# A change to a kernel

A Trainium2 kernel in Tile. Each change is traced through the code before it is run; then its result is given, and at the end why.

## The inputs

The reference program's inputs, by name, type and shape:

~~~text
r_token_idx: int32 [16384, 32]
r_mh1_idx: int32 [16384, 20]
r_mh2_idx: int32 [16384, 20]
r_mh3_idx: int32 [16384, 20]
r_oh1_idx: int32 [16384]
r_oh2_idx: int32 [16384]
r_oh3_idx: int32 [16384]
r_oh4_idx: int32 [16384]
L0_rec_word_emb: float32 [50000, 300]
L0_rec_emb_mh1: float32 [1000, 64]
L0_rec_emb_mh2: float32 [5000, 64]
L0_rec_emb_mh3: float32 [10000, 64]
L0_rec_emb_oh1: float32 [100, 64]
L0_rec_emb_oh2: float32 [50, 64]
L0_rec_emb_oh3: float32 [20, 64]
L0_rec_emb_oh4: float32 [1000, 64]
L0_rec_wide_mh1: float32 [1000, 1]
L0_rec_wide_mh2: float32 [5000, 1]
L0_rec_wide_mh3: float32 [10000, 1]
L0_rec_wide_oh1: float32 [100, 1]
L0_rec_wide_oh2: float32 [50, 1]
L0_rec_wide_oh3: float32 [20, 1]
L0_rec_wide_oh4: float32 [1000, 1]
L0_rec_W1: float32 [748, 1024]
L0_rec_b1: float32 [1024]
L0_rec_W2: float32 [1024, 512]
L0_rec_b2: float32 [512]
L0_rec_W3: float32 [512, 256]
L0_rec_b3: float32 [256]
L0_rec_Wd: float32 [256, 1]
L0_rec_bd: float32 [1]
~~~

## The kernel

This version passes the check below.

~~~python
from contextlib import ExitStack
import concourse.bass as bass
import concourse.tile as tile
from concourse import mybir
from concourse.masks import make_identity
from concourse._compat import with_exitstack
F32 = mybir.dt.float32
BF16 = mybir.dt.bfloat16
FP8 = mybir.dt.float8e3
I32 = mybir.dt.int32
U32 = mybir.dt.uint32
AF = mybir.ActivationFunctionType
ALU = mybir.AluOpType
AX = mybir.AxisListType
P = 128
N_TOK, TOK_D = 32, 300
N_MH, EMB = 20, 64
ROW = EMB + 1
D1, D2, D3 = 1024, 512, 256
TOK_GROUP = 2
TOK_LAG = 3
BLOCK = 512
HALF = P // 2
N_SMALL = 3 * N_MH + 4
ONEHOT = 6
STEPS = -(-HALF // ONEHOT)
LULL = 12
SMALL = ("o4", "e1", "e2", "e3", "o1", "o2", "o3")
WIDE_IN_FRONT = ("mh1", "mh3", "oh2")
G_COLS = TOK_D + 7 * ROW
IDX_MH = N_TOK
IDX_COLS = N_TOK + N_SMALL
@with_exitstack
def kernel_body(
    ctx: ExitStack,
    tc: tile.TileContext,
    idx: bass.AP,
    word: bass.AP,
    mh1: bass.AP,
    mh2: bass.AP,
    mh3: bass.AP,
    oh1: bass.AP,
    oh2: bass.AP,
    oh3: bass.AP,
    oh4: bass.AP,
    w1: bass.AP,
    b1: bass.AP,
    w2: bass.AP,
    b2: bass.AP,
    w3: bass.AP,
    b3: bass.AP,
    wd: bass.AP,
    bd: bass.AP,
    out: bass.AP,
):
    nc = tc.nc
    B = out.shape[0]
    NSUB = BLOCK // P
    M1, M2, M3 = D1 // P, D2 // P, D3 // P
    tables = {"o4": oh4, "e1": mh1, "e2": mh2, "e3": mh3, "o1": oh1, "o2": oh2, "o3": oh3}
    slices, n_h = {}, 0
    for f in SMALL:
        n = -(-tables[f].shape[0] // P)
        slices[f] = (n_h, n_h + n)
        n_h += n
    tokp = ctx.enter_context(tc.tile_pool(name="tok", bufs=2 * TOK_LAG))
    const = ctx.enter_context(tc.tile_pool(name="const", bufs=1))
    idxp = ctx.enter_context(tc.tile_pool(name="idx", bufs=2))
    keyp = ctx.enter_context(tc.tile_pool(name="keys", bufs=1))
    scp = ctx.enter_context(tc.tile_pool(name="sc", bufs=2))
    ohp = ctx.enter_context(tc.tile_pool(name="onehot", bufs=2))
    cp = ctx.enter_context(tc.tile_pool(name="counts", bufs=2))
    gp = ctx.enter_context(tc.tile_pool(name="g", bufs=NSUB + 1))
    wp = ctx.enter_context(tc.tile_pool(name="wide", bufs=2 * NSUB))
    xp = ctx.enter_context(tc.tile_pool(name="x", bufs=1))
    ps_h = ctx.enter_context(tc.tile_pool(name="ps_h", bufs=2, space=bass.MemoryType.PSUM))
    ps_c = ctx.enter_context(tc.tile_pool(name="ps_c", bufs=1, space=bass.MemoryType.PSUM))
    ps_g = ctx.enter_context(tc.tile_pool(name="ps_g", bufs=2, space=bass.MemoryType.PSUM))
    chunk_rows = [
        [(0, 128)],
        [(128, 256)],
        [(256, 300), (684, 748)],
        [(300, 428)],
        [(428, 556)],
        [(556, 684)],
    ]
    chunk_k = [sum(b - a for a, b in rows) for rows in chunk_rows]
    NK = len(chunk_rows)
    ident = const.tile([P, P], F32, name="ident")
    make_identity(nc, ident)
    ident_bf = const.tile([P, P], BF16, name="ident_bf")
    nc.vector.tensor_copy(ident_bf, ident)
    scale = const.tile([P, NK], F32, name="scale")
    nc.vector.memset(scale, 1.0)
    nc.vector.memset(scale[:, 0:2], 1.0 / N_TOK)
    nc.vector.memset(scale[0 : TOK_D - 256, 2:3], 1.0 / N_TOK)
    nc.vector.memset(scale[:, 3:4], 1.0 / N_MH)
    nc.vector.memset(scale[0:EMB, 4:5], 1.0 / N_MH)
    iota_i = const.tile([P, n_h], I32, name="iota_i")
    nc.gpsimd.iota(iota_i, pattern=[[1, n_h]], base=0, channel_multiplier=0)
    iota = const.tile([P, n_h], BF16, name="iota")
    nc.vector.tensor_copy(iota, iota_i)
    first = const.tile([P, 2, N_SMALL], I32, name="first")
    lookups = [("e1", N_MH), ("e2", N_MH), ("e3", N_MH), ("o1", 1), ("o2", 1), ("o3", 1), ("o4", 1)]
    at = 0
    for f, n in lookups:
        nc.vector.memset(first[:, :, at : at + n], slices[f][0])
        at += n
    terms = const.tile([P, n_h, 3 * ROW], BF16, name="terms")
    PART, CHUNK = n_h // 3, n_h // 6
    def load_tables(part0, tag):
        raw = xp.tile([P, PART, ROW], F32, name="raw", tag=tag)
        for f in SMALL:
            table, (h0, h1) = tables[f], slices[f]
            full, rest = divmod(table.shape[0], P)
            a, b = max(h0, part0), min(h0 + full, part0 + PART)
            if a < b:
                nc.sync.dma_start(
                    out=raw[:, a - part0 : b - part0, :],
                    in_=table[(a - h0) * P : (b - h0) * P, :].rearrange("(h p) d -> p h d", p=P),
                )
            if rest and part0 <= h0 + full < part0 + PART:
                nc.vector.memset(raw[:, h0 + full - part0, :], 0.0)
                nc.sync.dma_start(out=raw[0:rest, h0 + full - part0, :], in_=table[full * P :, :])
        return raw
    def convert_tables():
        tags = ("even", "odd")
        raws = [load_tables(k * PART, tags[k]) for k in range(2)]
        yield
        for part in range(n_h // PART):
            raw = raws[part]
            for a in range(0, PART, CHUNK):
                rows = raw[:, a : a + CHUNK, :]
                for c in range(3):
                    at = part * PART + a
                    term = terms[:, at : at + CHUNK, c * ROW : (c + 1) * ROW]
                    scale = 2.0 if c == 0 else 1.0
                    nc.scalar.activation(term, rows, AF.Copy, scale=scale)
                    if c < 2:
                        nc.vector.scalar_tensor_tensor(
                            rows, rows, scale, term, op0=ALU.mult, op1=ALU.subtract
                        )
                yield
            if part + 2 < n_h // PART:
                raws.append(load_tables((part + 2) * PART, tags[part % 2]))
    w1_sb = const.tile([P, NK, D1], F32, name="w1_sb")
    w2_sb = const.tile([P, M1, D2], F32, name="w2_sb")
    w3_sb = const.tile([P, M2, D3], F32, name="w3_sb")
    wd_sb = const.tile([P, M3], F32, name="wd_sb")
    b1_sb = const.tile([P, M1], F32, name="b1_sb")
    b2_sb = const.tile([P, M2], F32, name="b2_sb")
    b3_sb = const.tile([P, M3], F32, name="b3_sb")
    bd_sb = const.tile([1, 1], F32, name="bd_sb")
    def load_weights():
        for k, rows in enumerate(chunk_rows):
            at = 0
            for a, b in rows:
                nc.sync.dma_start(out=w1_sb[at : at + b - a, k, :], in_=w1[a:b, :])
                at += b - a
        nc.sync.dma_start(out=w2_sb, in_=w2.rearrange("(k p) m -> p k m", p=P))
        nc.sync.dma_start(out=w3_sb, in_=w3.rearrange("(k p) m -> p k m", p=P))
        for sb, dram in ((wd_sb, wd), (b1_sb, b1), (b2_sb, b2), (b3_sb, b3), (bd_sb, bd)):
            nc.sync.dma_start(out=sb, in_=dram)
    under_way = []
    def add_up(rows, g, first):
        a, b, n = rows[:, 0:TOK_D], rows[:, TOK_D : 2 * TOK_D], TOK_D
        if first:
            nc.vector.tensor_add(g[:, 0:n], a, b)
        else:
            nc.vector.tensor_add(a, a, b)
            nc.vector.tensor_add(g[:, 0:n], g[:, 0:n], a)
    def tokens(g, it):
        for q in range(N_TOK // TOK_GROUP):
            rows = tokp.tile([P, TOK_GROUP * TOK_D], F32, name="tok_rows")
            for t in range(TOK_GROUP):
                j = q * TOK_GROUP + t
                nc.gpsimd.indirect_dma_start(
                    out=rows[:, t * TOK_D : (t + 1) * TOK_D],
                    out_offset=None,
                    in_=word,
                    in_offset=bass.IndirectOffsetOnAxis(ap=it[:, j : j + 1], axis=0),
                )
            under_way.append((rows, g, q))
            if len(under_way) > TOK_LAG:
                rows, to, old_q = under_way.pop(0)
                add_up(rows, to, old_q == 0)
            yield 1
    def last_tokens():
        for rows, g, q in under_way:
            add_up(rows, g, q == 0)
    def load_indices(blk):
        b0 = blk * BLOCK
        it = idxp.tile([P, NSUB, N_TOK], I32, name="it")
        nc.sync.dma_start(
            out=it, in_=idx[b0 : b0 + BLOCK, 0:N_TOK].rearrange("(s p) c -> p s c", p=P)
        )
        ix = keyp.tile([P, NSUB // 2, 2, N_SMALL], I32, name="ix")
        for s in range(NSUB):
            nc.sync.dma_start(
                out=ix[(s % 2) * HALF : (s % 2 + 1) * HALF, s // 2],
                in_=idx[b0 + s * P : b0 + (s + 1) * P, IDX_MH:IDX_COLS].rearrange(
                    "(f p) c -> p f c", p=HALF
                ),
            )
        return it, ix
    def lookup_keys(ix):
        pairs = NSUB // 2
        low = keyp.tile([P, pairs, 2, N_SMALL], I32, name="low")
        nc.vector.tensor_single_scalar(low, ix, P - 1, op=ALU.bitwise_and)
        nc.vector.tensor_single_scalar(ix, ix, 7, op=ALU.logical_shift_right)
        keys = keyp.tile([P, pairs, 2, 2 * N_SMALL], BF16, name="keys")
        for r in range(pairs):
            view = keys[:, r].rearrange("p w (f c) -> p w f c", f=2)
            nc.vector.tensor_copy(view[:, 0], low[:, r])
            nc.vector.tensor_add(view[:, 1], ix[:, r], first)
        pk = ps_h.tile([P, pairs, 2, P], BF16, name="pk", tag="ph")
        for r in range(pairs):
            for w in range(2):
                nc.tensor.transpose(pk[:, r, w, :], keys[:, r, w, :], ident_bf)
        sc = scp.tile([P, pairs, 2, 2, HALF, 2], BF16, name="sc")
        n = pairs * 2 * P
        nc.vector.tensor_copy(
            sc.rearrange("p r w t b d -> p (r w t b) d"),
            pk.rearrange("p r w b -> p (r w b)").unsqueeze(2).to_broadcast([P, n, 2]),
        )
        return sc
    def one_hots(sc, s, i):
        b = i * ONEHOT
        rows = min(ONEHOT, HALF - b)
        row1 = ohp.tile([P, ONEHOT, P], BF16, name="row1")
        slice1 = ohp.tile([P, ONEHOT, n_h], BF16, name="slice1")
        for w, (one, n) in enumerate(((row1, P), (slice1, n_h))):
            shape = [P, rows, n // 2, 2]
            nc.vector.tensor_tensor(
                one[:, 0:rows, :].rearrange("p i (n d) -> p i n d", d=2),
                iota[:, 0:n].rearrange("p (n d) -> p n d", d=2).unsqueeze(1).to_broadcast(shape),
                sc[:, s // 2, w, s % 2, b : b + rows, :].unsqueeze(2).to_broadcast(shape),
                ALU.is_equal,
            )
        return row1, slice1
    def counts(cnt, hot, i):
        b = i * ONEHOT
        rows = min(ONEHOT, HALF - b)
        n = rows // 2
        pc = ps_c.tile([P, 2, 2, 512], F32, name="pc")
        for k in range(rows):
            for f in range(2):
                half = slice(f * HALF, (f + 1) * HALF)
                at = k % n * n_h
                nc.tensor.matmul(
                    pc[:, f, k // n, at : at + n_h],
                    hot[0][half, k, :],
                    hot[1][half, k, :],
                    start=True,
                    stop=True,
                )
        nc.scalar.activation(
            cnt[:, :, b : b + rows, :].rearrange("l f (g k) h -> l f g (k h)", g=2),
            pc[:, :, :, 0 : n * n_h],
            AF.Copy,
            scale=0.5,
            saturate=True,
        )
    def small_sums(g, cnt):
        by_slice = cnt.rearrange("l f p h -> l (f p) h")
        for i in (0, 2, 6, 4):
            pair = SMALL[i : i + 2]
            pg = ps_g.tile([P, 2, 3 * ROW], F32, name="pg")
            for j, f in enumerate(pair):
                h0, h1 = slices[f]
                for h in range(h0, h1):
                    nc.tensor.matmul(
                        pg[:, j, :], by_slice[:, :, h], terms[:, h, :], start=(h == h0), stop=(h == h1 - 1)
                    )
                    if h < h1 - 1:
                        yield 1
            at = TOK_D + i * ROW
            n = len(pair)
            nc.vector.tensor_reduce(
                g[:, at : at + n * ROW].rearrange("p (f d) -> p f d", f=n),
                pg[:, 0:n, :].rearrange("p f (c d) -> p f d c", c=3),
                AX.X,
                ALU.add,
            )
            yield n if i != 6 else n + LULL
    def wide_term(g):
        wide = wp.tile([P, 1], F32, name="wide")
        at = TOK_D + EMB
        nc.vector.tensor_reduce(
            wide,
            g[:, at : at + 6 * ROW].rearrange("p (c d) -> p c d", d=2 * ROW)[:, :, 0:2],
            AX.XY,
            ALU.add,
        )
        nc.vector.tensor_add(wide, wide, g[:, G_COLS - 1 : G_COLS])
        return wide
    def chunk(g, k):
        if k < 2:
            return g[:, k * P : (k + 1) * P]
        if k == 2:
            return g[:, 2 * P : TOK_D + EMB]
        at = TOK_D + (1 + 2 * (k - 3)) * ROW + 1
        return g[:, at : at + 2 * EMB]
    def transposed(gs):
        n = len(gs) * P
        x = xp.tile([P, NK, BLOCK], F32, name="x", tag="even")
        for k in range(NK):
            kk = chunk_k[k]
            pt = ps_h.tile([P, BLOCK], F32, name="pt", tag="ph")
            for s, g in enumerate(gs):
                nc.tensor.transpose(pt[:kk, s * P : (s + 1) * P], chunk(g, k), ident)
            nc.vector.tensor_scalar(
                x[:kk, k, 0:n], pt[:kk, 0:n], scale[:kk, k : k + 1], None, ALU.mult
            )
        return x
    def layer(dst, weights, bias, src, kks, n_out, n):
        for m in range(n_out):
            ph = ps_h.tile([P, BLOCK], F32, name="ph", tag="ph")
            for k, kk in enumerate(kks):
                nc.tensor.matmul(
                    ph[:, 0:n],
                    weights[:kk, k, m * P : (m + 1) * P],
                    src[:kk, k, 0:n],
                    start=(k == 0),
                    stop=(k == len(kks) - 1),
                )
                if k < len(kks) - 1:
                    yield 1
            nc.scalar.activation(dst[:, m, 0:n], ph[:, 0:n], AF.Relu, bias=bias[:, m : m + 1])
            yield 1
    def mlp(b0, x, wides):
        n = len(wides) * P
        h1 = xp.tile([P, M1, BLOCK], F32, name="h1", tag="odd")
        yield from layer(h1, w1_sb, b1_sb, x, chunk_k, M1, n)
        h2 = xp.tile([P, M2, BLOCK], F32, name="h2", tag="even")
        yield from layer(h2, w2_sb, b2_sb, h1, [P] * M1, M2, n)
        h3 = xp.tile([P, M3 + 1, BLOCK], F32, name="h3", tag="odd")
        yield from layer(h3, w3_sb, b3_sb, h2, [P] * M2, M3, n)
        po = ps_h.tile([1, BLOCK], F32, name="po", tag="ph")
        for k in range(M3):
            nc.tensor.matmul(
                po[:, 0:n], wd_sb[:, k : k + 1], h3[:, k, 0:n], start=(k == 0), stop=False
            )
        for s, wide in enumerate(wides):
            nc.tensor.matmul(
                po[:, s * P : (s + 1) * P], wide, ident, start=False, stop=(s == len(wides) - 1)
            )
        y = h3[0:1, M3, 0:n]
        nc.scalar.activation(y, po[:, 0:n], AF.Sigmoid, bias=bd_sb)
        nc.sync.dma_start(out=out[b0 : b0 + n, :].rearrange("n o -> o n"), in_=y)
        yield M3
    class Paced:
        def __init__(self, gen, size, n):
            self.gen, self.size, self.n = gen, size, n
            self.done = self.part = 0
        def go(self):
            self.part += 1
            while self.done * self.n < self.size * self.part:
                work = next(self.gen, None)
                if work is None:
                    return
                self.done += work
        def finish(self):
            for _ in self.gen:
                pass
    tiles = B // P
    mlp_size = NK * M1 + M1 * M2 + M2 * M3 + M3
    ctx.enter_context(tc.manual_schedule())
    sizes = [NSUB] * (tiles // NSUB - 1) + [NSUB - 2, 1, 1]
    it, ix = load_indices(0)
    tables_on_chip = convert_tables()
    next(tables_on_chip)
    sc = lookup_keys(ix)
    hot = one_hots(sc, 0, 0)
    gs, wides, layers, before, b0 = [], [], None, None, 0
    for t in range(tiles + 1):
        s = t % NSUB
        sums = None
        if before:
            sums = Paced(small_sums(*before), n_h + LULL, STEPS)
        if t < tiles:
            if s == 0 and t:
                it, sc = next_it, next_sc
            g = gp.tile([P, G_COLS], F32, name="g")
            cnt = cp.tile([P, 2, HALF, n_h], FP8, name="cnt", tag="counts")
            toks = Paced(tokens(g, it[:, s, :].bitcast(U32)), N_TOK // TOK_GROUP, STEPS)
        else:
            last_tokens()
        for i in range(STEPS):
            if t < tiles:
                hot_now = hot
                if s == 1 and i == 0 and t + NSUB < tiles:
                    next_it, ix = load_indices(t // NSUB + 1)
                if s == 2 and i == 0 and t + NSUB < tiles + 1:
                    next_sc = lookup_keys(ix)
                if i < STEPS - 1:
                    hot = one_hots(sc, s, i + 1)
                elif t + 1 < tiles:
                    hot = one_hots(next_sc if s == NSUB - 1 else sc, (s + 1) % NSUB, 0)
                counts(cnt, hot_now, i)
                if t == 0 and i % 3:
                    next(tables_on_chip, None)
                if t == 0 and i == STEPS - 1:
                    load_weights()
                toks.go()
            if sums:
                sums.go()
            if layers:
                layers.go()
        if before:
            sums.finish()
            gs.append(before[0])
            wides.append(wide_term(before[0]))
        before = (g, cnt) if t < tiles else None
        if t == 0:
            for _ in tables_on_chip:
                pass
        if len(gs) == sizes[0]:
            if layers:
                layers.finish()
            steps = STEPS * (sizes[1] if len(sizes) > 1 else 1)
            layers = Paced(mlp(b0, transposed(gs), wides), mlp_size, steps)
            b0 += len(gs) * P
            gs, wides, sizes = [], [], sizes[1:]
    layers.finish()
def kernel(**inputs):
    import numpy as np
    import concourse.bacc as bacc
    from concourse.bass_utils import run_bass_kernel_spmd
    a = {k: np.asarray(v) for k, v in inputs.items()}
    def w(name):
        return a["L0_rec_" + name]
    batch = a["r_token_idx"].shape[0]
    indices = [a["r_token_idx"], a["r_mh1_idx"], a["r_mh2_idx"], a["r_mh3_idx"]]
    indices += [a[f"r_oh{i}_idx"][:, None] for i in (1, 2, 3, 4)]
    laid = {"idx": np.concatenate(indices, axis=1), "word_emb": w("word_emb")}
    for t in ("mh1", "mh2", "mh3", "oh1", "oh2", "oh3", "oh4"):
        row = [w("emb_" + t), w("wide_" + t)]
        laid[t] = np.concatenate(row[::-1] if t in WIDE_IN_FRONT else row, axis=1)
    for i in (1, 2, 3):
        laid[f"W{i}"] = w(f"W{i}")
        laid[f"b{i}"] = w(f"b{i}").reshape(-1, P).T
    laid["Wd"] = w("Wd").reshape(-1, P).T
    laid["bd"] = w("bd").reshape(1, 1)
    nc = bacc.Bacc("TRN2", target_bir_lowering=False, num_devices=1)
    arrays, args = {}, []
    for name, x in laid.items():
        x = np.ascontiguousarray(x)
        arrays[f"in_{name}_dram"] = x
        args.append(
            nc.dram_tensor(
                f"in_{name}_dram", x.shape, mybir.dt.from_np(x.dtype), kind="ExternalInput"
            ).ap()
        )
    args.append(nc.dram_tensor("out_0_dram", (batch, 1), F32, kind="ExternalOutput").ap())
    with tile.TileContext(nc) as tc:
        kernel_body(tc, *args)
    r = run_bass_kernel_spmd(nc, [arrays], core_ids=[0])
    return r.results[0]["out_0_dram"]
~~~

## The check

Each version is built for the chip and then run in the instruction-level simulator with its race detector on. The run must end, and the outputs must be finite and agree with the reference within bounds. A version can fail by a data race, a semaphore race, a deadlock, NaN or inf, wrong values, a read of memory that it has not written, or a refusal by the build. The simulator fills memory that was never written with NaN and refuses most reads of bytes that still belong to an earlier tile. Tile gives a tile its slot at its first write; tiles of one tag take their slots in the order in which the code first writes them, while other ready work may be reordered; a deadlock over slots is found when the kernel is built. The race detector takes semaphore waits and drains, with what follows from them, as order. Queue order serves between TensorE's matmuls and transposes, except in the row-tile case below; on another engine it does not order a compute instruction's write after an earlier compute instruction's read, whatever the distance. It also counts as data races, when nothing orders them, two engines on one PSUM bank and 32-partition quadrant, reads included; two matmuls from different row tiles of one tiling mode into one bank and quadrant; and two Pool instructions in which different Q7 cores both read or both write the same 16 partitions, the cores being counted from each operand's start partition. A wait on an engine's compute instruction covers its earlier compute instructions. Most reads of SBUF or PSUM bytes last written under another tensor's name are refused, padding included.

## Change 1, to the kernel above

~~~diff
--- before.py
+++ after.py
@@ -17,14 +17,16 @@
 N_MH, EMB = 20, 64
 ROW = EMB + 1
 D1, D2, D3 = 1024, 512, 256
-TOK_GROUP = 2
-TOK_LAG = 3
+TOK_GROUP = 4
+TOK_LAG = 1
+TOK_RING = 3
 BLOCK = 512
 HALF = P // 2
 N_SMALL = 3 * N_MH + 4
 ONEHOT = 6
 STEPS = -(-HALF // ONEHOT)
 LULL = 12
+CHUNK_WORK = 2
 SMALL = ("o4", "e1", "e2", "e3", "o1", "o2", "o3")
 WIDE_IN_FRONT = ("mh1", "mh3", "oh2")
 G_COLS = TOK_D + 7 * ROW
@@ -63,7 +65,7 @@
         n = -(-tables[f].shape[0] // P)
         slices[f] = (n_h, n_h + n)
         n_h += n
-    tokp = ctx.enter_context(tc.tile_pool(name="tok", bufs=2 * TOK_LAG))
+    tokp = ctx.enter_context(tc.tile_pool(name="tok", bufs=1))
     const = ctx.enter_context(tc.tile_pool(name="const", bufs=1))
     idxp = ctx.enter_context(tc.tile_pool(name="idx", bufs=2))
     keyp = ctx.enter_context(tc.tile_pool(name="keys", bufs=1))
@@ -96,7 +98,7 @@
     nc.vector.memset(scale[0 : TOK_D - 256, 2:3], 1.0 / N_TOK)
     nc.vector.memset(scale[:, 3:4], 1.0 / N_MH)
     nc.vector.memset(scale[0:EMB, 4:5], 1.0 / N_MH)
-    iota_i = const.tile([P, n_h], I32, name="iota_i")
+    iota_i = keyp.tile([P, n_h], I32, name="iota_i", tag="low")
     nc.gpsimd.iota(iota_i, pattern=[[1, n_h]], base=0, channel_multiplier=0)
     iota = const.tile([P, n_h], BF16, name="iota")
     nc.vector.tensor_copy(iota, iota_i)
@@ -161,33 +163,35 @@
         nc.sync.dma_start(out=w3_sb, in_=w3.rearrange("(k p) m -> p k m", p=P))
         for sb, dram in ((wd_sb, wd), (b1_sb, b1), (b2_sb, b2), (b3_sb, b3), (bd_sb, bd)):
             nc.sync.dma_start(out=sb, in_=dram)
+    GROUP_ROWS = 1 + TOK_GROUP
+    ring = tokp.tile([P, TOK_RING * GROUP_ROWS, TOK_D], F32, name="ring")
+    n_groups = N_TOK // TOK_GROUP
     under_way = []
-    def add_up(rows, g, first):
-        a, b, n = rows[:, 0:TOK_D], rows[:, TOK_D : 2 * TOK_D], TOK_D
-        if first:
-            nc.vector.tensor_add(g[:, 0:n], a, b)
-        else:
-            nc.vector.tensor_add(a, a, b)
-            nc.vector.tensor_add(g[:, 0:n], g[:, 0:n], a)
-    def tokens(g, it):
-        for q in range(N_TOK // TOK_GROUP):
-            rows = tokp.tile([P, TOK_GROUP * TOK_D], F32, name="tok_rows")
-            for t in range(TOK_GROUP):
-                j = q * TOK_GROUP + t
+    features = {}
+    def add_up(t, q):
+        n = t * n_groups + q
+        row, next_row = (k % TOK_RING * GROUP_ROWS for k in (n, n + 1))
+        to = features[t][:, 0:TOK_D] if q == n_groups - 1 else ring[:, next_row, :]
+        rows = ring[:, row + (q == 0) : row + GROUP_ROWS, :]
+        nc.vector.tensor_reduce(to, rows.rearrange("p t d -> p d t"), AX.X, ALU.add)
+    def tokens(t, it):
+        for q in range(n_groups):
+            row = 1 + (t * n_groups + q) % TOK_RING * GROUP_ROWS
+            for r in range(TOK_GROUP):
+                j = q * TOK_GROUP + r
                 nc.gpsimd.indirect_dma_start(
-                    out=rows[:, t * TOK_D : (t + 1) * TOK_D],
+                    out=ring[:, row + r, :],
                     out_offset=None,
                     in_=word,
                     in_offset=bass.IndirectOffsetOnAxis(ap=it[:, j : j + 1], axis=0),
                 )
-            under_way.append((rows, g, q))
+            under_way.append((t, q))
             if len(under_way) > TOK_LAG:
-                rows, to, old_q = under_way.pop(0)
-                add_up(rows, to, old_q == 0)
+                add_up(*under_way.pop(0))
             yield 1
     def last_tokens():
-        for rows, g, q in under_way:
-            add_up(rows, g, q == 0)
+        for group in under_way:
+            add_up(*group)
     def load_indices(blk):
         b0 = blk * BLOCK
         it = idxp.tile([P, NSUB, N_TOK], I32, name="it")
@@ -205,7 +209,7 @@
         return it, ix
     def lookup_keys(ix):
         pairs = NSUB // 2
-        low = keyp.tile([P, pairs, 2, N_SMALL], I32, name="low")
+        low = keyp.tile([P, pairs, 2, N_SMALL], I32, name="low", tag="low")
         nc.vector.tensor_single_scalar(low, ix, P - 1, op=ALU.bitwise_and)
         nc.vector.tensor_single_scalar(ix, ix, 7, op=ALU.logical_shift_right)
         keys = keyp.tile([P, pairs, 2, 2 * N_SMALL], BF16, name="keys")
@@ -213,6 +217,9 @@
             view = keys[:, r].rearrange("p w (f c) -> p w f c", f=2)
             nc.vector.tensor_copy(view[:, 0], low[:, r])
             nc.vector.tensor_add(view[:, 1], ix[:, r], first)
+        return keys
+    def key_columns(keys):
+        pairs = NSUB // 2
         pk = ps_h.tile([P, pairs, 2, P], BF16, name="pk", tag="ph")
         for r in range(pairs):
             for w in range(2):
@@ -301,9 +308,8 @@
             return g[:, 2 * P : TOK_D + EMB]
         at = TOK_D + (1 + 2 * (k - 3)) * ROW + 1
         return g[:, at : at + 2 * EMB]
-    def transposed(gs):
+    def transposed(x, gs):
         n = len(gs) * P
-        x = xp.tile([P, NK, BLOCK], F32, name="x", tag="even")
         for k in range(NK):
             kk = chunk_k[k]
             pt = ps_h.tile([P, BLOCK], F32, name="pt", tag="ph")
@@ -312,7 +318,7 @@
             nc.vector.tensor_scalar(
                 x[:kk, k, 0:n], pt[:kk, 0:n], scale[:kk, k : k + 1], None, ALU.mult
             )
-        return x
+            yield CHUNK_WORK
     def layer(dst, weights, bias, src, kks, n_out, n):
         for m in range(n_out):
             ph = ps_h.tile([P, BLOCK], F32, name="ph", tag="ph")
@@ -328,8 +334,10 @@
                     yield 1
             nc.scalar.activation(dst[:, m, 0:n], ph[:, 0:n], AF.Relu, bias=bias[:, m : m + 1])
             yield 1
-    def mlp(b0, x, wides):
+    def mlp(b0, gs, wides):
         n = len(wides) * P
+        x = xp.tile([P, NK, BLOCK], F32, name="x", tag="even")
+        yield from transposed(x, gs)
         h1 = xp.tile([P, M1, BLOCK], F32, name="h1", tag="odd")
         yield from layer(h1, w1_sb, b1_sb, x, chunk_k, M1, n)
         h2 = xp.tile([P, M2, BLOCK], F32, name="h2", tag="even")
@@ -364,26 +372,26 @@
             for _ in self.gen:
                 pass
     tiles = B // P
-    mlp_size = NK * M1 + M1 * M2 + M2 * M3 + M3
+    mlp_size = NK * (CHUNK_WORK + M1) + M1 * M2 + M2 * M3 + M3
     ctx.enter_context(tc.manual_schedule())
     sizes = [NSUB] * (tiles // NSUB - 1) + [NSUB - 2, 1, 1]
     it, ix = load_indices(0)
     tables_on_chip = convert_tables()
     next(tables_on_chip)
-    sc = lookup_keys(ix)
+    sc = key_columns(lookup_keys(ix))
     hot = one_hots(sc, 0, 0)
     gs, wides, layers, before, b0 = [], [], None, None, 0
     for t in range(tiles + 1):
         s = t % NSUB
         sums = None
         if before:
-            sums = Paced(small_sums(*before), n_h + LULL, STEPS)
+            features[t - 1] = g = gp.tile([P, G_COLS], F32, name="g")
+            sums = Paced(small_sums(g, before), n_h + LULL, STEPS)
         if t < tiles:
             if s == 0 and t:
                 it, sc = next_it, next_sc
-            g = gp.tile([P, G_COLS], F32, name="g")
             cnt = cp.tile([P, 2, HALF, n_h], FP8, name="cnt", tag="counts")
-            toks = Paced(tokens(g, it[:, s, :].bitcast(U32)), N_TOK // TOK_GROUP, STEPS)
+            toks = Paced(tokens(t, it[:, s, :].bitcast(U32)), n_groups, STEPS)
         else:
             last_tokens()
         for i in range(STEPS):
@@ -392,7 +400,7 @@
                 if s == 1 and i == 0 and t + NSUB < tiles:
                     next_it, ix = load_indices(t // NSUB + 1)
                 if s == 2 and i == 0 and t + NSUB < tiles + 1:
-                    next_sc = lookup_keys(ix)
+                    next_keys = lookup_keys(ix)
                 if i < STEPS - 1:
                     hot = one_hots(sc, s, i + 1)
                 elif t + 1 < tiles:
@@ -403,15 +411,17 @@
                 if t == 0 and i == STEPS - 1:
                     load_weights()
                 toks.go()
+            if s == 2 and i == 1 and t + NSUB < tiles + 1:
+                next_sc = key_columns(next_keys)
             if sums:
                 sums.go()
             if layers:
                 layers.go()
         if before:
             sums.finish()
-            gs.append(before[0])
-            wides.append(wide_term(before[0]))
-        before = (g, cnt) if t < tiles else None
+            gs.append(g)
+            wides.append(wide_term(g))
+        before = cnt if t < tiles else None
         if t == 0:
             for _ in tables_on_chip:
                 pass
@@ -419,7 +429,7 @@
             if layers:
                 layers.finish()
             steps = STEPS * (sizes[1] if len(sizes) > 1 else 1)
-            layers = Paced(mlp(b0, transposed(gs), wides), mlp_size, steps)
+            layers = Paced(mlp(b0, gs, wides), mlp_size, steps)
             b0 += len(gs) * P
             gs, wides, sizes = [], [], sizes[1:]
     layers.finish()
~~~

### Trace

1. The hunks, in order.
 - Constants: TOK_GROUP 2→4, TOK_LAG 3→1, new TOK_RING = 3, new CHUNK_WORK = 2.
 - Pool `tok` goes to bufs=1. `iota_i` moves to `keyp` under tag "low", and `low` gets that tag.
 - One tile `ring` [P, 15, 300] F32 replaces the rotating `tok_rows`. `add_up` becomes one `tensor_reduce`, and `features[t]` names the last destination.
 - `lookup_keys` is cut in two, and `key_columns` holds the transposes and `sc`.
 - `transposed` becomes a generator inside `mlp`, and `x` is made there. `mlp_size` grows.
 - `g` is made one iteration later. `before` is now `cnt` alone.

2. Ring indices. `k % TOK_RING * GROUP_ROWS` is (k%3)*5. Group n uses base 5(n%3); `row = 1 + ... % TOK_RING * GROUP_ROWS` puts tokens at base+1 to base+4.
 - n=0: DMAs into rows 1–4, nothing popped.
 - n=1: rows 6–9, then add_up(0,0) reads rows 1–4 (`row + (q == 0)`) and writes row 5.
 - n=2: rows 11–14, then add_up(0,1) reads rows 5–9 and writes row 10.
 - n=3: rows 1–4 again. Their reader add_up(0,0) is already in the program. Then add_up(0,2) reads 10–14 and writes row 0.
 - n=4: rows 6–9, then add_up(0,3) reads 0–4 and writes row 5.

 Row 0 is first read after its write. No reduce writes a row that it reads.

3. Is a first group ever contaminated by the previous total? Group (t,7) writes `features[t][:, 0:TOK_D]`, not the ring. Group (t+1,0) skips its base row, whatever n%3 is; n=8 has base 10 and reads 11–14. Each sum covers 8×4 = 32 tokens once.

4. Is the WAR between a DMA into rows 1–4 and the earlier VectorE reduce ordered? Both go through the tile `ring`, whose accesses Tile tracks, and the reader precedes the writer in program order, so the dependency is forward. The same holds for the running row, read by one reduce and rewritten two groups later. Neither dependency relies on engine order. There is no cycle: the DMA of group n waits for the reduce of n-3, popped when n-2 was issued.

5. Does `features[t]` exist when it is needed? STEPS = ceil(64/6) = 11. `Paced` with size 8 ends with done=8, since 7*11 < 88, so iteration t leaves only (t,7) under way. In iteration t+1, `features[t - 1] = g = gp.tile(...)` (evaluated with the new t) precedes `toks.go()`, whose first part issues (t+1,0) and pops (t,7). For t = tiles, `if before:` comes before the `last_tokens()` branch, so the final group also has its tile. `features[t]` is looked up only for q=7.

6. Shapes of the reduce. `rows.rearrange("p t d -> p d t")` gives [P,300,5] or [P,300,4]. Reduced over X it gives [P,300], matching both destinations. All is F32 in SBUF and legal on VectorE. The indirect DMA output `ring[:, row + r, :]` is [P,300], as before.

7. Slots of `g`, 5 of them. With block 0 in g0–g3, g4 is first written at i=0 of the next iteration, in slot 5. The transposes of block 0 now come later. mlp_size = 6*(2+8)+32+8+2 = 102, over 44 steps that is 2.3 per step, and 12 units of chunk work end by about step 6. So g5's first write, one iteration on, follows the last read of g0. The middle trip repeats: g8 takes the slot of g3, already released. At the tail (sizes 2,1,1) at most five are live and the pace is faster. No slot wait points forward.

8. Tags "even" and "odd". `x` is first written in the first `layers.go()`, or for the last block in `layers.finish()`. The earlier holder of "even" is `raw`, drained by `for _ in tables_on_chip`, or `h2` of the previous mlp, drained by `layers.finish()`. `h1` follows after all reads of the previous `h3`. `x` writes [:kk, k, 0:n], and `layer` reads just those. The generator keeps the old `gs` and `wides` lists, since the names are rebound to new lists. The `wide` pool holds 8 and at most two blocks of 4 are live.

9. Can the PSUM tag "ph" (2 slots) block? At s=2, i=1 a half-accumulated `ph` may hold one slot. `pk` takes the other and is read out inside `key_columns` before another "ph" tile is written. `pt` is likewise written and read before its yield. One open tile plus one transient fits. Live tiles have banks of their own, so `start` in one does not clear another's bits.

10. Split keys. `next_keys` is set at s=2, i=0 and used at i=1 under the same condition; t+NSUB < tiles+1 implies t < tiles. `next_sc` is first used at s=3, i=10. `keys` and `low` have one slot, next written a block later. `sc` has two, and the older is still needed through s=3. `iota_i` is written by Pool and read by the copy into `iota` before `low` is first written; `low` is fully written before its reads.

11. Does `before = cnt` break anything? `small_sums(g, before)` matches the signature (g, cnt). `if before:` tests a tile object rather than a tuple; its truth test is not in the printed lines, and an ordinary object is true.

12. Space. The ring is 18,000 B against 14,400 B, less `iota_i`. n_h is not printed as a number, but the shapes of the seven tables give it: 8+8+40+79+1+1+1 = 138. With n_h = 138, padded to 32 B: ring 18,016; const 100,640; idx 1,024; keys 3,072; sc 4,096; onehot 6,400; counts 35,328; g 15,200; wide 256; x 12,288+16,384 = 28,672. The sum is 212,704, against about 212,800 (about 208 KiB in the Trainium skill's "SBUF — State Buffer"). It fits by about 100 B. With 132 it is about 4 KB less. With 144 the old kernel itself comes to about 213.9 kB, over that limit, though it passes. Only 138 is admissible, and with it the kernel fits narrowly.

13. Order of features. `wide_term(g)` follows `sums.finish()`. Chunk 2 reads g[:, 256:364], both parts written in an earlier iteration. Scale and order of columns are unchanged.

14. Weighing. No ordering or value fault was found. The riskiest new access is the reuse of ring rows by the token DMAs, closed by `if len(under_way) > TOK_LAG: add_up(*under_way.pop(0))` with three ring groups. What remains is the narrow space sum and the truth test of a tile. The forecast is a pass.

Verdict before the run: it passes the check (chance of passing: 84 in 100).

### Result

The version passed the check. It also gave the right result on a Trainium2 chip.

## Why change 1 passed

A near version deadlocked:

~~~text
DeadlockException: Deadlock detected!
Tile tok_rows_2771 (needed by I-2774, InstDMACopy from kernel.py::178) is waiting for a slot of tag 'tok_rows' (without tag= or offset=, a tile's tag is its name) of pool 'tok' (bufs=6); all of that tag's slots are held by tok_rows_2557, tok_rows_2566, tok_rows_2622, tok_rows_2670, tok_rows_2678, tok_rows_2724.
Tile g_2530 (needed by I-2677, InstTensorTensor from kernel.py::169) is waiting for a slot of tag 'g' (without tag= or offset=, a tile's tag is its name) of pool 'g' (bufs=5); all of that tag's slots are held by g_1051, g_1554, g_169, g_2042, g_556.
[cut]
~~~

From that version to this one (the hunks that bear on the fault; 3 others are left out):

~~~diff
--- before.py
+++ after.py
@@ -18,6 +18,7 @@
 ROW = EMB + 1
 D1, D2, D3 = 1024, 512, 256
-TOK_GROUP = 2
-TOK_LAG = 3
+TOK_GROUP = 4
+TOK_LAG = 1
+TOK_RING = 3
 BLOCK = 512
 HALF = P // 2
@@ -163,31 +164,33 @@
         for sb, dram in ((wd_sb, wd), (b1_sb, b1), (b2_sb, b2), (b3_sb, b3), (bd_sb, bd)):
             nc.sync.dma_start(out=sb, in_=dram)
+    GROUP_ROWS = 1 + TOK_GROUP
+    ring = tokp.tile([P, TOK_RING * GROUP_ROWS, TOK_D], F32, name="ring")
+    n_groups = N_TOK // TOK_GROUP
     under_way = []
-    def add_up(rows, g, first):
-        a, b, n = rows[:, 0:TOK_D], rows[:, TOK_D : 2 * TOK_D], TOK_D
-        if first:
-            nc.vector.tensor_add(g[:, 0:n], a, b)
-        else:
-            nc.vector.tensor_add(a, a, b)
-            nc.vector.tensor_add(g[:, 0:n], g[:, 0:n], a)
-    def tokens(g, it):
-        for q in range(N_TOK // TOK_GROUP):
-            rows = tokp.tile([P, TOK_GROUP * TOK_D], F32, name="tok_rows")
-            for t in range(TOK_GROUP):
-                j = q * TOK_GROUP + t
+    features = {}
+    def add_up(t, q):
+        n = t * n_groups + q
+        row, next_row = (k % TOK_RING * GROUP_ROWS for k in (n, n + 1))
+        to = features[t][:, 0:TOK_D] if q == n_groups - 1 else ring[:, next_row, :]
+        rows = ring[:, row + (q == 0) : row + GROUP_ROWS, :]
+        nc.vector.tensor_reduce(to, rows.rearrange("p t d -> p d t"), AX.X, ALU.add)
+    def tokens(t, it):
+        for q in range(n_groups):
+            row = 1 + (t * n_groups + q) % TOK_RING * GROUP_ROWS
+            for r in range(TOK_GROUP):
+                j = q * TOK_GROUP + r
                 nc.gpsimd.indirect_dma_start(
-                    out=rows[:, t * TOK_D : (t + 1) * TOK_D],
+                    out=ring[:, row + r, :],
                     out_offset=None,
                     in_=word,
                     in_offset=bass.IndirectOffsetOnAxis(ap=it[:, j : j + 1], axis=0),
                 )
-            under_way.append((rows, g, q))
+            under_way.append((t, q))
             if len(under_way) > TOK_LAG:
-                rows, to, old_q = under_way.pop(0)
-                add_up(rows, to, old_q == 0)
+                add_up(*under_way.pop(0))
             yield 1
     def last_tokens():
-        for rows, g, q in under_way:
-            add_up(rows, g, q == 0)
+        for group in under_way:
+            add_up(*group)
     def load_indices(blk):
         b0 = blk * BLOCK
@@ -383,11 +386,11 @@
         sums = None
         if before:
-            sums = Paced(small_sums(*before), n_h + LULL, STEPS)
+            features[t - 1] = g = gp.tile([P, G_COLS], F32, name="g")
+            sums = Paced(small_sums(g, before), n_h + LULL, STEPS)
         if t < tiles:
             if s == 0 and t:
                 it, sc = next_it, next_sc
-            g = gp.tile([P, G_COLS], F32, name="g")
             cnt = cp.tile([P, 2, HALF, n_h], FP8, name="cnt", tag="counts")
-            toks = Paced(tokens(g, it[:, s, :].bitcast(U32)), N_TOK // TOK_GROUP, STEPS)
+            toks = Paced(tokens(t, it[:, s, :].bitcast(U32)), n_groups, STEPS)
         else:
             last_tokens()
@@ -417,7 +420,7 @@
         if before:
             sums.finish()
-            gs.append(before[0])
-            wides.append(wide_term(before[0]))
-        before = (g, cnt) if t < tiles else None
+            gs.append(g)
+            wides.append(wide_term(g))
+        before = cnt if t < tiles else None
         if t == 0:
             for _ in tables_on_chip:
~~~

The place most likely to break is the `g` tag: five slots, while `yield from transposed(x, gs)` spreads the reads of a finished block over the next iteration. What keeps it right is `features[t - 1] = g = gp.tile(...)` together with `to = features[t][:, 0:TOK_D] if q == n_groups - 1 else ring[:, next_row, :]`. Running totals stay in the ring, so g4 is first written in iteration 5, in the fifth slot, and g5 only in iteration 6. Block 0's last transposes are issued in iteration 5 at i=4.

The near version wrote token sums straight into `g` of the current tile. With a lag of three groups, g5's first add is issued in iteration 5 at i=2. g0 to g3 are still needed by transposes issued up to i=4, and g4 holds the fifth slot.

The message shows this: `g_2530` waits with five `g` tiles holding all slots. The blocked instruction is an InstTensorTensor, likely the first `tensor_add` into g5. `tok_rows_2771` waits too, likely because the adds that would free its slots are that one and those behind it. The message supplies the slot rule; the order comes from the code. The build found the deadlock, so that version never reached a chip.

The trace in hindsight. Step 7 decided it: it placed g5's first write one iteration after block 0's transposes begin. One count there is loose, though not wrong as a bound: "12 units of chunk work end by about step 6". With size 102 over 44 steps, `Paced` has done 4, 6, 8, 10 and 12 after successive calls, so the sixth chunk is issued in the fifth, i=4. The conclusion survives.

Steps 2, 3 and 5 recount correctly, and the ring order holds. Step 12's total of 212,704 recounts, with `n_h` = 138 from the shapes of the tables, but the space is narrow. Step 11 rested on a tile's truth test that is not printed. The pass settles both doubts: the kernel fits, and `if before:` works.

To carry over. When reads of pooled tiles are deferred into paced work, find the step of each later tile's first write and of the last deferred read of the slot it needs. With five slots, four held by the block and one by the next tile, the sixth first write must be issued after that read wherever, as here under `manual_schedule`, that read waits for work that stands behind the write on its engine.
